# A change to a kernel

A Trainium2 kernel in Tile. Each change is traced through the code before it is run; then its result is given, and at the end why.

## The reference

~~~python
import numpy as np
import jax
import jax.numpy as jnp
def _softmax(x, axis=-1):
    return jax.nn.softmax(x, axis=axis)
def _gelu(x):
    return jax.nn.gelu(x, approximate=True)
def _silu(x):
    return jax.nn.silu(x)
def _sigmoid(x):
    return jax.nn.sigmoid(x)
def _layernorm(x, axis=-1, eps=1e-05):
    m = jnp.mean(x, axis=axis, keepdims=True)
    v = jnp.var(x, axis=axis, keepdims=True)
    return (x - m) / jnp.sqrt(v + eps)
def _scatter_add(tgt, idx, src, axis=0):
    return tgt.at[idx].add(src)
def _segment_sum(src, seg, n):
    return jax.ops.segment_sum(src, seg, n)
kernel_name = 'mk_xattn_ffn_d1_seqx_r4_c1189e'
def setup_inputs(seed: int=0):
    np.random.seed(seed)
    _w = jnp.asarray
    def _rec_inputs():
        import jax
        import jax.numpy as jnp
        _rk = jax.random.key(seed)
        x = -0.0003929 + 0.9999 * jax.random.normal(jax.random.fold_in(_rk, 1), (16, 112, 256), jnp.float32)
        _lenS = 112 - jax.random.randint(jax.random.fold_in(_rk, 7), (16,), 0, max(1, 112 // 4) + 1, jnp.int32)
        _lenS2 = 375 - jax.random.randint(jax.random.fold_in(_rk, 8), (16,), 0, max(1, 375 // 4) + 1, jnp.int32)
        _ctx_1024P = jax.random.normal(jax.random.fold_in(_rk, 11), (16, 16, 256), jnp.float32)
        _ctx_1024c = jax.random.dirichlet(jax.random.fold_in(_rk, 511), 0.3 * jnp.ones((16,), jnp.float32), (16, 375))
        _ctx_1024t = jnp.einsum('bsk,bkd->bsd', _ctx_1024c, _ctx_1024P)
        _ctx_1024t = _ctx_1024t * jax.lax.rsqrt(jnp.mean(jnp.square(_ctx_1024t)) + 1e-12) * 0.953939
        ctx_1024 = 2.81802e-05 + 1.00001 * (_ctx_1024t + 0.3 * jax.random.normal(jax.random.fold_in(_rk, 611), (16, 375, 256), jnp.float32))
        return (x, ctx_1024)
    x, ctx_1024 = _rec_inputs()
    def _L0_xattn_setup():
        import jax, jax.numpy as jnp
        import numpy as np
        DIM = 256
        B, TQ, TK = (8, 512, 512)
        key = jax.random.key(seed)
        ks = jax.random.split(key, 8)
        s = 1.0 / np.sqrt(DIM)
        return {'texto': jax.random.normal(ks[0], (B, TQ, DIM), dtype=jnp.float32), 'imagen': jax.random.normal(ks[1], (B, TK, DIM), dtype=jnp.float32), 'Wq': jax.random.normal(ks[2], (DIM, DIM), dtype=jnp.float32) * s, 'bq': jnp.zeros((DIM,), dtype=jnp.float32), 'Wk': jax.random.normal(ks[3], (DIM, DIM), dtype=jnp.float32) * s, 'bk': jnp.zeros((DIM,), dtype=jnp.float32), 'Wv': jax.random.normal(ks[4], (DIM, DIM), dtype=jnp.float32) * s, 'bv': jnp.zeros((DIM,), dtype=jnp.float32)}
    _L0_xattn_all = _L0_xattn_setup()
    _L0_xattn_in = {k: v for k, v in _L0_xattn_all.items() if k in ('Wq', 'bq', 'Wk', 'bk', 'Wv', 'bv')}
    del _L0_xattn_all
    def _L0_ffn_setup():
        import jax, jax.numpy as jnp
        import numpy as np
        B, S, H = (2, 256, 256)
        E, F = (8, 1024)
        GATE_TEMP = 0.1
        key = jax.random.key(seed)
        ks = jax.random.split(key, 6)
        s_h = 1.0 / np.sqrt(H)
        s_f = 1.0 / np.sqrt(F)
        return {'hidden_states': jax.random.normal(ks[0], (B, S, H), dtype=jnp.float32), 'w_router': jax.random.normal(ks[1], (H, E), dtype=jnp.float32) * s_h, 'w_gating': jax.random.normal(ks[2], (H, E), dtype=jnp.float32) * s_h, 'w_gate': jax.random.normal(ks[3], (E, H, F), dtype=jnp.float32) * s_h, 'w_up': jax.random.normal(ks[4], (E, H, F), dtype=jnp.float32) * s_h, 'w_down': jax.random.normal(ks[5], (E, F, H), dtype=jnp.float32) * s_f}
    _L0_ffn_all = _L0_ffn_setup()
    _L0_ffn_in = {k: v for k, v in _L0_ffn_all.items() if k in ('w_router', 'w_gating', 'w_gate', 'w_up', 'w_down')}
    del _L0_ffn_all
    return {'x': x, 'ctx_1024': ctx_1024, 'L0_xattn_Wq': _L0_xattn_in['Wq'], 'L0_xattn_bq': _L0_xattn_in['bq'], 'L0_xattn_Wk': _L0_xattn_in['Wk'], 'L0_xattn_bk': _L0_xattn_in['bk'], 'L0_xattn_Wv': _L0_xattn_in['Wv'], 'L0_xattn_bv': _L0_xattn_in['bv'], 'L0_ffn_w_router': _L0_ffn_in['w_router'], 'L0_ffn_w_gating': _L0_ffn_in['w_gating'], 'L0_ffn_w_gate': _L0_ffn_in['w_gate'], 'L0_ffn_w_up': _L0_ffn_in['w_up'], 'L0_ffn_w_down': _L0_ffn_in['w_down']}
def reference(x, ctx_1024, L0_xattn_Wq, L0_xattn_bq, L0_xattn_Wk, L0_xattn_bk, L0_xattn_Wv, L0_xattn_bv, L0_ffn_w_router, L0_ffn_w_gating, L0_ffn_w_gate, L0_ffn_w_up, L0_ffn_w_down):
    import jax
    import jax.numpy as jnp
    def _L0_xattn_ref(texto, imagen, Wq, bq, Wk, bk, Wv, bv):
        import jax, jax.numpy as jnp
        import numpy as np
        DIM = 256
        B, TQ, TK = (8, 512, 512)
        q = texto @ Wq + bq
        k = imagen @ Wk + bk
        v = imagen @ Wv + bv
        scale = 1.0 / jnp.sqrt(jnp.asarray(texto.shape[-1], dtype=q.dtype))
        scores = jnp.einsum('bqd,bkd->bqk', q, k) * scale
        attn = jax.nn.softmax(scores, axis=-1)
        return jnp.einsum('bqk,bkd->bqd', attn, v)
    def _L0_ffn_ref(hidden_states, w_router, w_gating, w_gate, w_up, w_down):
        import jax, jax.numpy as jnp
        import numpy as np
        B, S, H = (2, 256, 256)
        E, F = (8, 1024)
        GATE_TEMP = 0.1
        x = hidden_states
        router_probs = jax.nn.softmax(jnp.einsum('bsh,he->bse', x, w_router), axis=-1)
        gate_weights = jax.nn.softmax(jnp.einsum('bsh,he->bse', x, w_gating) / GATE_TEMP, axis=-1)
        g = jnp.einsum('bsh,ehf->ebsf', x, w_gate)
        u = jnp.einsum('bsh,ehf->ebsf', x, w_up)
        h = jax.nn.silu(g) * u
        expert_out = jnp.einsum('ebsf,efh->ebsh', h, w_down)
        cw = router_probs * gate_weights
        cw = cw / (jnp.sum(cw, axis=-1, keepdims=True) + 1e-09)
        out = jnp.einsum('ebsh,bse->bsh', expert_out, cw)
        return out
    x = x + _L0_xattn_ref(_layernorm(x, axis=-1), ctx_1024, L0_xattn_Wq, L0_xattn_bq, L0_xattn_Wk, L0_xattn_bk, L0_xattn_Wv, L0_xattn_bv)
    x = x + _L0_ffn_ref(_layernorm(x, axis=-1), L0_ffn_w_router, L0_ffn_w_gating, L0_ffn_w_gate, L0_ffn_w_up, L0_ffn_w_down)
    return x
_drawn_inputs = setup_inputs
def setup_inputs(seed=0):
    import zlib
    import numpy as np
    out = dict(_drawn_inputs(seed))
    spreads = {'L0_xattn_bq': (0.0, 0.312), 'L0_xattn_bk': (0.0, 0.8), 'L0_xattn_bv': (0.0, 0.1)}
    factors = {}
    for name, (base, spread) in spreads.items():
        noise = np.random.default_rng([zlib.crc32(name.encode()), seed]).standard_normal(out[name].shape)
        drawn = base * np.exp(spread * noise) if base else spread * noise
        out[name] = jnp.asarray(drawn.astype(out[name].dtype))
    for name, factor in factors.items():
        out[name] = (out[name] * factor).astype(out[name].dtype)
    return out
~~~

## The kernel

This version passes the check below.

~~~python
from contextlib import ExitStack
import concourse.bass as bass
import concourse.tile as tile
from concourse import mybir
from concourse.masks import make_identity
from concourse._compat import with_exitstack
F32 = mybir.dt.float32
FR = mybir.dt.float32r
AF = mybir.ActivationFunctionType
ALU = mybir.AluOpType
ET = mybir.EngineType
AX = mybir.AxisListType
PSUM = bass.MemoryType.PSUM
X_A11, X_A12, X_A22, X_S1, X_S2, X_S3, X_S4 = range(7)
W_B11, W_B22, W_B21, W_T1, W_T2, W_T3, W_T4 = range(7)
PROD = {
    1: (X_A11, W_B11),
    2: (X_A12, W_B21),
    3: (X_S4, W_B22),
    4: (X_A22, W_T4),
    5: (X_S1, W_T1),
    6: (X_S2, W_T2),
    7: (X_S3, W_T3),
}
@with_exitstack
def kernel_body(
    ctx: ExitStack,
    tc: tile.TileContext,
    x: bass.AP,
    cx: bass.AP,
    Wq: bass.AP,
    bq: bass.AP,
    Wk: bass.AP,
    bk: bass.AP,
    Wv: bass.AP,
    bv: bass.AP,
    w_router: bass.AP,
    w_gating: bass.AP,
    w_gate: bass.AP,
    w_up: bass.AP,
    w_down: bass.AP,
    out: bass.AP,
):
    nc = tc.nc
    P = 128
    B, TQ, D = x.shape
    TK = cx.shape[1]
    E, _, FF = w_gate.shape
    KC = D // P
    NJ = FF // (2 * P)
    NT = B * TQ
    KT = 125
    NK = TK // KT
    G = 4
    GT = G * TQ
    NH = 2
    HT = NT // NH
    HB = B // NH
    N = HT // 2
    NTT = HT // P
    SCALE = 1.0 / 16.0
    EPS = 1e-5
    out_f = out.rearrange("b t d -> (b t) d")
    cpool = ctx.enter_context(tc.tile_pool(name="const", bufs=1))
    fpool = ctx.enter_context(tc.tile_pool(name="ffn", bufs=2))
    apool = ctx.enter_context(tc.tile_pool(name="attn", bufs=2))
    spool = ctx.enter_context(tc.tile_pool(name="small", bufs=3))
    pspool = ctx.enter_context(tc.tile_pool(name="ps", bufs=1, space=PSUM))
    def f(t):
        return t.bitcast(F32)
    def psum(tag, name):
        return pspool.tile([P, 512], F32, tag=tag, name=name)
    TAGS_ALL = ["a", "A", "B", "C", "D0", "D1", "D2", "D3"]
    tags = {"list": TAGS_ALL, "n": 0}
    def psa(shape, name):
        t = psum(tags["list"][tags["n"] % len(tags["list"])], name)
        tags["n"] += 1
        n = 1
        for s in shape[1:]:
            n *= s
        v = t[: shape[0], :n]
        if len(shape) == 3:
            v = v.rearrange("p (a b) -> p a b", a=shape[1])
        return v
    ident = cpool.tile([P, P], F32, name="ident")
    make_identity(nc, ident)
    nhalf = cpool.tile([P, G], F32, name="nhalf")
    nc.vector.memset(nhalf, -0.5)
    warm = cpool.tile([P, G], F32, name="warm")
    nc.scalar.activation(warm, nhalf, AF.Exp)
    xs_hi = [cpool.tile([P, N], FR, name=f"xs_hi{i}") for i in range(7)]
    xs_lo = [cpool.tile([P, N], FR, name=f"xs_lo{i}") for i in range(7)]
    x1T = cpool.tile([P, KC, HT], F32, name="x1T")
    acc = [cpool.tile([P, D], F32, name=f"acc{t}") for t in range(NT // P)]
    cw = cpool.tile([P, NT // P, E], F32, name="cw")
    wv_sb = cpool.tile([P, KC, D], F32, name="wv_sb")
    m_sb = cpool.tile([P, KC, D], F32, name="m_sb")
    r_sb = cpool.tile([P, KC], F32, name="r_sb")
    bv_b = cpool.tile([P, D], F32, name="bv_b")
    v_b = cpool.tile([P, D], F32, name="v_b")
    bqk_b = cpool.tile([P, 1], F32, name="bqk_b")
    wr = cpool.tile([P, KC, 2 * E], F32, name="wr")
    xg = {}
    ctxs = {}
    def load_x(g):
        t = apool.tile([TQ, G, D], F32, tag="xg", name=f"xg{g}", bufs=3)
        nc.sync.dma_start(t, x[g * G : (g + 1) * G].rearrange("b t d -> t b d"))
        xg[g] = t
    def load_ctx(b, pool=apool, tag="ctx", bufs=2):
        t = pool.tile([KT, NK, D], F32, tag=tag, name=f"ctx{b}", bufs=bufs)
        nc.sync.dma_start(t, cx[b].rearrange("(c p) d -> p c d", p=KT))
        ctxs[b] = t
    wn = fpool.tile([P, 2, KC, D], F32, tag="hhi", name="wn", bufs=4)
    wT = fpool.tile([P, 2, KC, D], F32, tag="hlo", name="wT", bufs=4)
    bk_c = spool.tile([P, KC], F32, tag="bk_c", name="bk_c", bufs=1)
    b_b = fpool.tile([P, 2, D], F32, tag="dhi", name="b_b", bufs=2)
    bkb = cpool.tile([P, KC, P], F32, name="bkb")
    def load_weights():
        nc.scalar.dma_start(wn[:, 0], Wq.rearrange("(c p) d -> p c d", p=P))
        nc.sync.dma_start(wn[:, 1], Wk.rearrange("(c p) d -> p c d", p=P))
        with nc.allow_non_contiguous_dma(reason="bias columns"):
            nc.scalar.dma_start(bk_c, bk.rearrange("(c p) -> p c", p=P))
        for i, b in enumerate((bq, bk)):
            nc.scalar.dma_start(
                b_b[:, i], b.rearrange("(o d) -> o d", o=1).to_broadcast([P, D])
            )
        nc.scalar.dma_start(bv_b, bv.rearrange("(o d) -> o d", o=1).to_broadcast([P, D]))
        nc.scalar.dma_start(wv_sb, Wv.rearrange("(c p) d -> p c d", p=P))
        nc.scalar.dma_start(wr[:, :, :E], w_router.rearrange("(c p) e -> p c e", p=P))
        nc.scalar.dma_start(wr[:, :, E:], w_gating.rearrange("(c p) e -> p c e", p=P))
    def turn_weights():
        for s in range(2):
            for j in range(KC):
                ps = psa([P, D], f"ps_w{s}{j}")
                for i in range(KC):
                    nc.tensor.transpose(
                        ps[:, i * P : (i + 1) * P], wn[:, s, i, j * P : (j + 1) * P], ident
                    )
                nc.scalar.copy(wT[:, s, j, :], ps)
    def join_weights():
        for i in range(KC):
            ps = psa([P, D], f"ps_m{i}")
            for j in range(KC):
                nc.tensor.matmul(
                    ps, wT[:, 0, j, i * P : (i + 1) * P], wT[:, 1, j, :],
                    start=(j == 0), stop=(j == KC - 1),
                )
            nc.scalar.copy(m_sb[:, i, :], ps)
    def join_biases():
        junk = apool.tile([P, D], F32, tag="junk", name="junkb", bufs=1)
        for i in range(KC):
            nc.vector.tensor_tensor_reduce(
                out=junk, in0=wn[:, 1, i, :], in1=b_b[:, 0], scale=1.0, scalar=0.0,
                op0=ALU.mult, op1=ALU.add, accum_out=r_sb[:, i : i + 1],
            )
        nc.vector.tensor_tensor_reduce(
            out=junk, in0=b_b[:, 1], in1=b_b[:, 0], scale=1.0, scalar=0.0,
            op0=ALU.mult, op1=ALU.add, accum_out=bqk_b,
        )
        ps = psa([P, D], "ps_vb")
        for j in range(KC):
            nc.tensor.matmul(
                ps, bkb[:, j, :], wT[:, 0, j, :], start=(j == 0), stop=(j == KC - 1)
            )
        nc.vector.tensor_copy(v_b, ps)
    qkT = {}
    cs = {}
    def attn_group(g):
        xt = xg[g]
        st = spool.tile([TQ, G, nc.vector.BN_STATS_DIM], F32, tag="st4", name=f"sta{g}", bufs=2)
        mv = spool.tile([TQ, G, nc.vector.BN_AGGR_DIM], F32, tag="mv4", name=f"mva{g}", bufs=2)
        rs = spool.tile([TQ, G], F32, tag="rs4", name=f"rsa{g}", bufs=2)
        for i in range(G):
            if i % 2 == 0:
                yield "rest", 1
            nc.vector.bn_stats(st[:, i, :], xt[:, i, :])
            nc.vector.bn_aggr(mv[:, i, :], st[:, i, :])
        nc.vector.tensor_scalar_add(rs, mv[:, :, 1], EPS)
        nc.gpsimd.tensor_tensor(rs, rs, nhalf[:TQ, :G], op=ALU.pow)
        xn = apool.tile([TQ, G, D], F32, tag="xn", name=f"xn{g}", bufs=1)
        for i in range(G):
            if i % 2 == 0:
                yield "rest", 1
            nc.vector.tensor_scalar(
                xn[:, i, :], xt[:, i, :], mv[:, i, 0:1], rs[:, i : i + 1],
                op0=ALU.subtract, op1=ALU.mult,
            )
            nc.gpsimd.tensor_add(xt[:, i, :], xt[:, i, :], bv_b[:TQ])
        xnT = apool.tile([P, KC, GT], F32, tag="xnT", name=f"xnT{g}", bufs=1)
        c = spool.tile([TQ, G], F32, tag="c", name=f"c{g}", bufs=2)
        junk = apool.tile([TQ, D], F32, tag="junk", name=f"junk{g}", bufs=1)
        for k in range(KC):
            yield "end", None
            ps = psa([P, GT], f"ps_xT{g}_{k}")
            for i in range(G):
                nc.tensor.transpose(
                    ps[:, i * TQ : (i + 1) * TQ], xn[:, i, k * P : (k + 1) * P], ident[:TQ, :TQ]
                )
            nc.scalar.copy(xnT[:, k, :], ps)
        qk = apool.tile([P, KC, GT], F32, tag="qkT", name=f"qkT{g}")
        for m in range(KC):
            yield "end", None
            ps = psa([P, GT], f"ps_qk{g}_{m}")
            for k in range(KC):
                nc.tensor.matmul(
                    ps, m_sb[:, k, m * P : (m + 1) * P], xnT[:, k, :],
                    start=(k == 0), stop=(k == KC - 1),
                )
            nc.scalar.activation(qk[:, m, :], ps, AF.Identity, bias=r_sb[:, m : m + 1])
            for i in range(2 * m, 2 * m + 2):
                nc.vector.tensor_tensor_reduce(
                    out=junk, in0=xn[:, i, :], in1=v_b[:TQ], scale=1.0, scalar=0.0,
                    op0=ALU.mult, op1=ALU.add, accum_out=c[:, i : i + 1],
                )
        nc.vector.tensor_scalar(c, c, bqk_b[:TQ], None, op0=ALU.add)
        cs[g] = c
        qkT[g] = qk
    def attn_batch(b, spread):
        g, i = divmod(b, G)
        ct = ctxs[b]
        if spread:
            t = apool.tile([P, KC, TK], F32, tag="ctT", name=f"ctT{b}", bufs=1)
            ctT = [t[:, k, :] for k in range(KC)]
        else:
            ctT = [tmp("s", f"ctT{b}_{k}", 11)[:, :TK] for k in range(KC)]
        for k in range(KC):
            yield (("end", 1), ("mid", 0))[k]
            ps = psa([P, TK], f"ps_cT{b}_{k}")
            for c in range(NK):
                nc.tensor.transpose(
                    ps[:, c * KT : (c + 1) * KT], ct[:, c, k * P : (k + 1) * P], ident[:KT, :KT]
                )
            if k == 0 or spread:
                nc.scalar.copy(ctT[k], ps)
            else:
                nc.vector.tensor_copy(ctT[k], ps)
        yield "end", 0
        while g not in qkT:
            yield "end", 0
        sc = psa([TQ, TK], f"ps_s{b}")
        for k in range(KC):
            nc.tensor.matmul(
                sc, qkT[g][:, k, i * TQ : (i + 1) * TQ], ctT[k],
                start=(k == 0), stop=(k == KC - 1),
            )
        if spread:
            yield "head", 1
        mx = spool.tile([TQ, 1], F32, tag="mx", name=f"mx{b}")
        nc.vector.reduce_max(mx, sc, axis=AX.X)
        cb = cs[g][:, i : i + 1]
        nc.vector.tensor_scalar(mx, mx, cb, None, op0=ALU.add)
        nb = spool.tile([TQ, 1], F32, tag="nb", name=f"nb{b}")
        nc.vector.tensor_scalar(nb, cb, mx, SCALE, op0=ALU.subtract, op1=ALU.mult)
        yield "act", 1
        p = apool.tile([TQ, TK], F32, tag="p", name=f"p{b}")
        l = spool.tile([TQ, 1], F32, tag="l", name=f"l{b}")
        nc.scalar.activation(p, sc, AF.Exp, bias=nb, scale=SCALE, accum_out=l)
        if spread:
            nc.scalar.activation(warm, nhalf, AF.Silu)
        yield "end", 1
        pT = apool.tile([KT, NK, TQ], F32, tag="pT", name=f"pT{b}")
        ps = psa([KT, NK, TQ], f"ps_pT{b}")
        for c in range(NK):
            nc.tensor.transpose(ps[:, c, :], p[:, c * KT : (c + 1) * KT], ident[:TQ, :TQ])
        if spread:
            yield "act", 0
        nc.scalar.copy(pT, ps)
        rl = spool.tile([TQ, 1], F32, tag="rl", name=f"rl{b}")
        nc.vector.reciprocal(rl, l)
        yield "mid", 0
        aT = apool.tile([P, KC, TQ], F32, tag="aT", name=f"aT{b}", bufs=2)
        ps = psa([P, KC, TQ], f"ps_aT{b}")
        for k in range(KC):
            for c in range(NK):
                nc.tensor.matmul(
                    ps[:, k, :], ct[:, c, k * P : (k + 1) * P], pT[:, c, :],
                    start=(c == 0), stop=(c == NK - 1),
                )
        nc.scalar.copy(aT, ps)
        yield "end", 1
        po = psa([TQ, D], f"ps_o{b}")
        for k in range(KC):
            nc.tensor.matmul(po, aT[:, k, :], wv_sb[:, k, :], start=(k == 0), stop=(k == KC - 1))
        if spread:
            yield "rest", 0
        x1 = apool.tile([TQ, D], F32, tag="x1", name=f"x1_{b}", bufs=2)
        nc.vector.scalar_tensor_tensor(
            x1, po, rl, xg[g][:, i, :], op0=ALU.mult, op1=ALU.add
        )
        t0 = b * TQ
        while t0 < (b + 1) * TQ:
            tt, p0 = divmod(t0, P)
            n = min(P - p0, (b + 1) * TQ - t0)
            nc.sync.dma_start(acc[tt][p0 : p0 + n, :], x1[t0 - b * TQ : t0 - b * TQ + n, :])
            t0 += n
        st = spool.tile([TQ, nc.vector.BN_STATS_DIM], F32, tag="st1", name=f"stb{b}")
        mv = spool.tile([TQ, nc.vector.BN_AGGR_DIM], F32, tag="mv1", name=f"mvb{b}")
        nc.vector.bn_stats(st, x1)
        nc.vector.bn_aggr(mv, st)
        rs = spool.tile([TQ, 1], F32, tag="rs1", name=f"rsb{b}")
        nc.vector.tensor_scalar_add(rs, mv[:, 1:2], EPS)
        nc.gpsimd.tensor_tensor(rs, rs, nhalf[:TQ, :1], op=ALU.pow)
        yield "tail", 0
        x1n = apool.tile([TQ, D], F32, tag="x1n", name=f"x1n{b}", bufs=2)
        nc.vector.tensor_scalar(x1n, x1, mv[:, 0:1], rs, op0=ALU.subtract, op1=ALU.mult)
        yield "mid", 1
        ps = psa([P, KC, TQ], f"ps_x1T{b}")
        for k in range(KC):
            nc.tensor.transpose(ps[:, k, :], x1n[:, k * P : (k + 1) * P], ident[:TQ, :TQ])
        cols = slice((b % HB) * TQ, (b % HB + 1) * TQ)
        nc.scalar.copy(x1T[:, :, cols], ps)
    def blocks_of_x(c0, c1):
        return [x1T[:, k, s * N + c0 : s * N + c1] for s in range(2) for k in range(KC)]
    def split_x(i, src, c0, c1, eng):
        nc.scalar.copy(xs_hi[i][:, c0:c1], src)
        eng.tensor_sub(xs_lo[i][:, c0:c1], src, f(xs_hi[i][:, c0:c1]))
    def logits(h, ps, j):
        for k in range(KC):
            nc.tensor.matmul(
                ps[:, j, :], x1T[:, k, j * P : (j + 1) * P], wr[:, k, :],
                start=(k == 0), stop=(k == KC - 1),
            )
    def route(h):
        yield "mid", 1
        ps = psa([P, NTT, 2 * E], f"ps_lg{h}")
        for j in range(NTT):
            logits(h, ps, j)
        yield "tail", 1
        lg = spool.tile([P, NTT, 2, E], F32, tag="lg", name=f"lg{h}", bufs=1)
        nc.vector.tensor_copy(lg, ps.rearrange("p j (s e) -> p j s e", s=2))
        mx = spool.tile([P, NTT, 2], F32, tag="lmx", name=f"lmx{h}", bufs=1)
        nc.vector.reduce_max(mx, lg, axis=AX.X)
        nc.vector.tensor_sub(lg, lg, mx.unsqueeze(3).to_broadcast([P, NTT, 2, E]))
        yield "act", 0
        nc.scalar.activation(lg[:, :, 0, :], lg[:, :, 0, :], AF.Exp)
        nc.scalar.activation(lg[:, :, 1, :], lg[:, :, 1, :], AF.Exp, scale=10.0)
        yield "rest", 1
        sm = spool.tile([P, NTT, 2], F32, tag="lsm", name=f"lsm{h}", bufs=1)
        nc.vector.reduce_sum(sm, lg, axis=AX.X)
        nc.vector.reciprocal(sm, sm)
        nc.vector.tensor_mul(lg, lg, sm.unsqueeze(3).to_broadcast([P, NTT, 2, E]))
        yield "rest", 1
        pr = spool.tile([P, NTT, E], F32, tag="lpr", name=f"lpr{h}", bufs=1)
        nc.vector.tensor_mul(pr, lg[:, :, 0, :], lg[:, :, 1, :])
        ps_ = spool.tile([P, NTT], F32, tag="lps", name=f"lps{h}", bufs=1)
        nc.vector.reduce_sum(ps_, pr, axis=AX.X)
        nc.vector.tensor_scalar_add(ps_, ps_, 1e-9)
        nc.vector.reciprocal(ps_, ps_)
        nc.vector.tensor_mul(
            cw[:, h * NTT : (h + 1) * NTT, :], pr, ps_.unsqueeze(2).to_broadcast([P, NTT, E])
        )
    steps = [(h, e, j, m) for h in range(NH) for e in range(E) for j in range(NJ) for m in range(2)]
    wts = {}
    wds = {}
    raws = {}
    def load_raw(n):
        if n >= len(steps) or n in raws:
            return
        h, e, j, m = steps[n]
        src = (w_gate, w_up)[m]
        fs = slice(2 * j * P, (2 * j + 2) * P)
        raw = fpool.tile([P, 4, P], F32, tag="raw", name=f"raw{n}", bufs=4)
        nc.sync.dma_start(
            raw.rearrange("p (k s) f -> p k (s f)", k=KC),
            src[e, :, fs].rearrange("(k p) f -> p k f", p=P),
        )
        rd = None
        if m == 1:
            rd = fpool.tile([P, 2, D], F32, tag="rawd", name=f"rawd{n}", bufs=2)
            nc.sync.dma_start(rd, w_down[e, fs, :].rearrange("(s p) d -> p s d", p=P))
        raws[n] = (raw, rd)
    def load_t(n):
        if n >= len(steps):
            return
        load_raw(n)
        raw = raws[n][0]
        b12, b11, b22, b21 = (raw[:, i, :] for i in range(4))
        tt = fpool.tile([P, 4, P], F32, tag="tt", name=f"tt{n}", bufs=2)
        t1, t2, t3, t4 = (tt[:, i, :] for i in range(4))
        nc.gpsimd.tensor_sub(t1, b12, b11)
        nc.gpsimd.tensor_sub(t3, b22, b12)
        nc.gpsimd.tensor_sub(t2, b22, t1)
        nc.gpsimd.tensor_sub(t4, b21, t2)
        hi = fpool.tile([P, 7, P], FR, tag="whi", name=f"whi{n}", bufs=3)
        lo = fpool.tile([P, 7, P], FR, tag="wlo", name=f"wlo{n}", bufs=3)
        wts[n] = (hi, lo)
        tts[n] = tt
    def wparts(n):
        return ((slice(0, 3), raws[n][0][:, 1:4]), (slice(3, 7), tts[n]))
    def load_hi(n, part):
        if n < len(steps):
            d, w = wparts(n)[part]
            nc.scalar.copy(wts[n][0][:, d], w)
    def load_lo(n):
        if n < len(steps) and n not in ready:
            ready.add(n)
            for d, w in wparts(n):
                nc.gpsimd.tensor_sub(wts[n][1][:, d], w, f(wts[n][0][:, d]))
    ready = set()
    tts = {}
    def load_d(n):
        rd = raws[n][1]
        dhi = fpool.tile([P, 2, D], FR, tag="dhi", name=f"dhi{n}", bufs=2)
        dlo = fpool.tile([P, 2, D], FR, tag="dlo", name=f"dlo{n}", bufs=2)
        nc.scalar.copy(dhi, rd)
        nc.gpsimd.tensor_sub(dlo, rd, f(dhi))
        wds[n] = (dhi, dlo)
    PASSES = ((0, 0), (0, 1), (1, 0))
    downs = []
    banks = {}
    done = {}
    def down_group():
        n, h, e, fi, t, hs, first, last = downs.pop(0)
        if (h, e) not in banks:
            banks[(h, e)] = {}
        bk_ = banks[(h, e)]
        opening = t // 2 not in bk_
        if opening:
            gather(t // 2)
            bk_[t // 2] = psum(f"D{t // 2}", f"pd{h}_{e}_{t // 2}")
        pd = bk_[t // 2][:, (t % 2) * D : (t % 2 + 1) * D]
        for s, (a, w) in enumerate(PASSES):
            nc.tensor.matmul(
                pd, hs[a][:, t * P : (t + 1) * P], wds[n][w][:, fi, :],
                start=(opening and s == 0), stop=(last and s == 2), skip_group_check=True,
            )
        if last:
            done.setdefault(t // 2, []).append((h, e, t, pd))
    def gather(bank, aside=False):
        if len(done.get(bank, ())) < min(2, NTT - 2 * bank):
            return
        for h, e, t, pd in done.pop(bank):
            tt = h * NTT + t
            w = cw[:, tt, e : e + 1]
            if aside:
                y = fpool.tile([P, D], F32, tag="y", name=f"y{h}_{e}_{t}", bufs=2)
                nc.scalar.activation(y, pd, AF.Copy, scale=w)
                nc.gpsimd.tensor_add(acc[tt], acc[tt], y)
            else:
                nc.vector.scalar_tensor_tensor(
                    acc[tt], pd, w, acc[tt], op0=ALU.mult, op1=ALU.add
                )
            if e == E - 1:
                nc.sync.dma_start(out_f[tt * P : (tt + 1) * P, :], acc[tt])
    def prod(n, ps, i, start, stop):
        xi, wi = PROD[i]
        for s, (w, a) in enumerate(PASSES):
            nc.tensor.matmul(
                ps, wts[n][w][:, wi, :], (xs_hi, xs_lo)[a][xi],
                start=(start and s == 0), stop=(stop and s == 2), skip_group_check=True,
            )
    KEEP = 6
    def unwritten(d):
        n, _, _, fi, t = d[:5]
        halves = ((0,), (0, 1), (1,))[(t > 2) + (t > 3)]
        return n == newest[0] and any(f"hlo{T}{1 - fi}" in carry for T in halves)
    newest = [None]
    owed = [0]
    def fill(k, old_only=False):
        owed[0] += k
        while owed[0] and len(downs) > KEEP and not unwritten(downs[0]) and not (
            old_only and downs[0][0] == newest[0]
        ):
            down_group()
            owed[0] -= 1
        if len(downs) <= KEEP:
            owed[0] = 0
    sg = {}
    def tmp(tag, n, bufs=1):
        return fpool.tile([P, N], F32, tag=tag, name=f"{tag}_{n}", bufs=bufs)
    def silu(n, blk, src):
        s = tmp("s", f"{n}s", 11) if blk == (0, 0) else src
        nc.scalar.activation(s, src, AF.Silu)
        sg[blk] = s
    carry = {}
    def finish(*names):
        for name in names:
            if name in carry:
                carry.pop(name)()
    def parts(hid, blk):
        T, F = blk
        return [t[:, T * N : (T + 1) * N] for t in hid[F]]
    def keep_hidden(hid, blk):
        hi, lo = parts(hid, blk)
        s = sg[blk]
        nc.scalar.copy(hi, s)
        carry["hlo%d%d" % blk] = lambda: nc.vector.tensor_sub(lo, s, f(hi))
    def put_off(hid, blk, src):
        s = sg[blk]
        hi, lo = parts(hid, blk)
        carry["hf%d%d" % blk] = lambda: nc.vector.tensor_mul(s, s, src)
        carry["hhi%d%d" % blk] = lambda: nc.scalar.copy(hi, s)
        carry["hlo%d%d" % blk] = lambda: nc.vector.tensor_sub(lo, s, f(hi))
    waiting = []
    def offer(place, kind):
        for it in waiting:
            if it[1][0] == place and it[1][1] in (kind, None):
                it[1] = next(it[0], None)
                if it[1] is None:
                    waiting.remove(it)
                return
    def background(gen):
        waiting.append([gen, next(gen)])
    def step(n, new_x=None):
        h, e, j, m = steps[n]
        up = m == 1
        load_raw(n + 3)
        load_t(n + 2)
        load_lo(n + 1)
        if up:
            hid = [
                (
                    fpool.tile([P, HT], FR, tag="hhi", name=f"hhi{n}_{F}", bufs=4),
                    fpool.tile([P, HT], FR, tag="hlo", name=f"hlo{n}_{F}", bufs=4),
                )
                for F in range(2)
            ]
        def renew(*blocks):
            if new_x:
                for k in blocks:
                    new_x(k)
        pa, pb, pc = (psum(t, f"p{t}{n}")[:, :N] for t in "ABC")
        finish("hf10", "hf01", "lo_S3")
        if up:
            finish("hlo11")
            gather(1)
        offer("head", m)
        prod(n, pa, 1, True, False)
        v1 = tmp("v1", n, 2)
        nc.scalar.copy(v1, pa)
        finish("silu01", "hhi10", "hhi01")
        offer("act", m)
        renew("A11")
        prod(n, pb, 6, True, False)
        w16 = tmp("s", f"{n}w", 11)
        nc.vector.tensor_add(w16, v1, pb)
        if up:
            finish("hlo10")
            newest[0] = n
            finish("lo_A11")
        else:
            finish("hlo00", "hlo01")
            gather(2, True)
        load_hi(n + 2, 0)
        renew("S2")
        prod(n, pc, 5, True, False)
        fill(1, not up)
        prod(n, pa, 2, False, True)
        if up:
            nc.vector.tensor_mul(sg[(0, 0)], sg[(0, 0)], pa)
            load_hi(n + 2, 1)
            load_d(n)
            renew("S1")
        else:
            silu(n, (0, 0), pa)
            gather(3, True)
            load_hi(n + 2, 1)
        prod(n, pb, 7, False, False)
        u3 = tmp("s", f"{n}u", 11)
        nc.vector.tensor_add(u3, v1, pb)
        c22 = u3
        nc.vector.tensor_add(c22, u3, pc)
        offer("rest", m)
        fill(2)
        offer("mid", m)
        fill(1)
        if up:
            keep_hidden(hid, (0, 0))
            renew("A12")
        else:
            gather(0)
            silu(n, (1, 1), c22)
        prod(n, pb, 4, False, True)
        c21 = tmp("s", f"{n}c", 11)
        nc.vector.tensor_add(c21, v1, pb)
        if up:
            nc.vector.tensor_mul(sg[(1, 1)], sg[(1, 1)], c22)
            keep_hidden(hid, (1, 1))
            finish("lo_S1")
            offer("tail", m)
            renew("S3", "A22")
        else:
            silu(n, (1, 0), c21)
            offer("tail", m)
        fill(2)
        prod(n, pc, 3, False, True)
        c12 = w16
        nc.vector.tensor_add(c12, w16, pc)
        fill(1)
        offer("end", m)
        renew("S4")
        if up:
            for blk, src in (((1, 0), c21), ((0, 1), c12)):
                put_off(hid, blk, src)
        else:
            carry["silu01"] = lambda: silu(n, (0, 1), c12)
        if up:
            T_OF = (range(0, 3), range(4, NTT), range(3, 4))
            order = [(0, t) for t in T_OF[0]]
            order += [(1, t) for t in T_OF[1]]
            order += [(0, t) for t in T_OF[1]] + [(0, 3)]
            order += [(1, t) for t in T_OF[0]] + [(1, 3)]
            seen = set()
            for F, t in order:
                last = j == NJ - 1 and t in seen
                seen.add(t)
                downs.append((n, h, e, 1 - F, t, hid[F], j == 0, last))
    ctx.enter_context(tc.manual_schedule(engines={ET.PE, ET.DVE, ET.Activation, ET.Pool}))
    V, GP = nc.vector, nc.gpsimd
    def go(gen, n=1):
        for _ in range(n):
            next(gen, None)
    def ctx_early(b):
        load_ctx(b, fpool, ("hhi", "hlo")[b % 2], 4)
    FIRST = HB + 2
    start = [max(0, 2 * b - 2) for b in range(FIRST)]
    load_x(0)
    load_weights()
    for b in range(5):
        ctx_early(b)
    load_x(1)
    load_x(2)
    groups = {0: attn_group(0)}
    batches = {}
    at = [0] * FIRST
    def batch(b, n=1):
        if at[b] == 0:
            batches[b] = attn_batch(b, False)
            next(batches[b])
        go(batches[b], n)
        at[b] += n
    def tick(t, order=(3, 4, 2, 5, 6, 0, 1, 8, 7)):
        for s in order:
            for b in range(FIRST):
                if t - start[b] == s == at[b] and not (b >= HB and s == 8):
                    batch(b)
        for b in range(5, FIRST):
            if t == start[b] - 4:
                ctx_early(b)
    go(groups[0], 3)
    nc.vector.tensor_copy(bkb, bk_c.unsqueeze(2).to_broadcast([P, KC, P]))
    turn_weights()
    go(groups[0], 2)
    batch(0, 2)
    go(groups[0], 2)
    join_weights()
    batch(1, 2)
    join_biases()
    batch(2, 2)
    go(groups[0], 2)
    batch(0)
    batch(1)
    batch(3, 2)
    a_sum = []
    for tag in ("whi", "wlo"):
        t = fpool.tile([P, 2, N], F32, tag=tag, name=f"sx{tag}", bufs=3)
        a_sum += [t[:, 0, :], t[:, 1, :]]
    def sums(b, eng):
        c0 = (b - HB // 2) * TQ
        c1 = c0 + TQ
        a11, a12, a21, a22 = blocks_of_x(c0, c1)
        s1, s2, s3, s4 = (t[:, c0:c1] for t in a_sum)
        nc.vector.tensor_add(s1, a21, a22)
        nc.vector.tensor_sub(s2, s1, a11)
        split_x(X_S2, s2, c0, c1, eng)
        nc.vector.tensor_sub(s3, a11, a21)
        split_x(X_S1, s1, c0, c1, eng)
        nc.vector.tensor_sub(s4, a12, s2)
        split_x(X_S3, s3, c0, c1, eng)
        split_x(X_A22, a22, c0, c1, eng)
        split_x(X_S4, s4, c0, c1, eng)
    groups[1], groups[2], last = attn_group(1), None, start[HB - 1] + 8
    for t in range(3, last - 1):
        tick(t, (6, 4, 2, 0, 8) if t == last - 2 else (3, 4, 2, 5, 6, 0, 1, 8, 7))
        go(groups[1], {3: 3, 4: 2, 5: 1, 6: 1, 7: 2}.get(t, 0))
        if t == 8:
            groups[2] = attn_group(2)
        if 8 <= t <= 15:
            go(groups[2], 2 if t == 8 else 1)
        if t in (6, 8):
            load_t(t // 2 - 3)
        if t in (9, 11):
            load_hi(t // 2 - 4, 0)
            load_hi(t // 2 - 4, 1)
        if t == 10:
            load_lo(0)
        if t == 11:
            load_x(3)
        if t in (12, 14):
            i = t // 2 - 6
            split_x((X_A11, X_A12)[i], blocks_of_x(0, N)[i], 0, N, GP)
        if t in (last - 5, last - 3):
            sums(HB - 4 + (t - last + 5) // 2, GP)
    tick(last - 1, (3, 5, 4, 6))
    sums(HB - 2, GP)
    tick(last - 1, (7,))
    tick(last, (8,))
    sums(HB - 1, V)
    tick(last)
    tags["list"] = ["a"]
    def second_half():
        for b, place in ((HB + 1, ("mid", 0)), (HB, ("rest", 1))):
            yield place
            yield from batches[b]
        for b in range(FIRST, B):
            if b + 1 < B:
                load_ctx(b + 1)
            yield from attn_batch(b, True)
        yield from route(1)
        yield from sums_later()
    def sums_later():
        a11, a12, a21, a22 = blocks_of_x(0, N)
        for i in range(2):
            t = apool.tile([P, KC, GT], F32, tag="qkT", name=f"sx{i}b")
            a_sum[2 * i], a_sum[2 * i + 1] = t[:, 0, :], t[:, 1, :]
        s1, s2, s3, s4 = a_sum
        for o, u, v, op in (
            (s1, a21, a22, ALU.add), (s2, s1, a11, ALU.subtract),
            (s3, a11, a21, ALU.subtract), (s4, a12, s2, ALU.subtract),
        ):
            if o is not s2 and o is not s4:
                yield "rest", 1
            nc.gpsimd.tensor_tensor(o, u, v, op=op)
    def new_x(name):
        a11, a12, a21, a22 = blocks_of_x(0, N)
        s1, s2, s3, s4 = a_sum
        i, src = {
            "A11": (X_A11, a11), "A12": (X_A12, a12), "A22": (X_A22, a22), "S1": (X_S1, s1),
            "S2": (X_S2, s2), "S3": (X_S3, s3), "S4": (X_S4, s4),
        }[name]
        nc.scalar.copy(xs_hi[i], src)
        if name in ("A11", "S1", "S3"):
            carry["lo_" + name] = lambda: V.tensor_sub(xs_lo[i], src, f(xs_hi[i]))
        else:
            GP.tensor_sub(xs_lo[i], src, f(xs_hi[i]))
    load_ctx(FIRST)
    per_half = len(steps) // NH
    for n in range(len(steps)):
        if n == 0:
            background(route(0))
            background(second_half())
            background(attn_group(3))
        assert not (waiting and n == per_half - 1)
        step(n, new_x if n == per_half - 1 else None)
    KEEP = 0
    finish("hf10", "hf01", "hlo11", "hhi10", "hhi01", "hlo00", "hlo10", "hlo01")
    while downs:
        down_group()
        for bank in range(4):
            gather(bank)
_INS = [
    "x", "ctx_1024", "L0_xattn_Wq", "L0_xattn_bq", "L0_xattn_Wk", "L0_xattn_bk", "L0_xattn_Wv",
    "L0_xattn_bv", "L0_ffn_w_router", "L0_ffn_w_gating", "L0_ffn_w_gate", "L0_ffn_w_up",
    "L0_ffn_w_down",
]
_OUTS = [((16, 112, 256), "float32")]
def kernel(**inputs):
    import numpy as _np
    import concourse.bacc as _bacc
    import concourse.tile as _tile
    from concourse import mybir as _mybir
    from concourse.bass_utils import run_bass_kernel_spmd as _run
    nc = _bacc.Bacc("TRN2", target_bir_lowering=False, num_devices=1)
    arrays, args = {}, []
    for name in _INS:
        a = _np.ascontiguousarray(inputs[name])
        arrays[f"in_{name}_dram"] = a
        args.append(
            nc.dram_tensor(
                f"in_{name}_dram", a.shape, _mybir.dt.from_np(a.dtype), kind="ExternalInput"
            ).ap()
        )
    for i, (shape, dtype) in enumerate(_OUTS):
        dt = _mybir.dt.from_np(_np.dtype(dtype))
        args.append(nc.dram_tensor(f"out_{i}_dram", shape, dt, kind="ExternalOutput").ap())
    with _tile.TileContext(nc) as tc:
        kernel_body(tc, *args)
    r = _run(nc, [arrays], core_ids=[0])
    got = tuple(r.results[0][f"out_{i}_dram"] for i in range(len(_OUTS)))
    return got[0]
~~~

## The check

Each version is built for the chip and then run in the instruction-level simulator with its race detector on. The run must end, and the outputs must be finite and agree with the reference within bounds. A version can fail by a data race, a semaphore race, a deadlock, NaN or inf, wrong values, a read of memory that it has not written, or a refusal by the build. The simulator fills memory that was never written with NaN and refuses most reads of bytes that still belong to an earlier tile. Tile gives a tile its slot at its first write; tiles of one tag take their slots in the order in which the code first writes them, while other ready work may be reordered; a deadlock over slots is found when the kernel is built.

## Change 1, to the kernel above

~~~diff
--- before.py
+++ after.py
@@ -560,6 +560,7 @@
         nc.vector.tensor_add(u3, v1, pb)
         c22 = u3
         nc.vector.tensor_add(c22, u3, pc)
+        crowded = any(it[1] == ("rest", 0) for it in waiting)
         offer("rest", m)
         fill(2)
         offer("mid", m)
@@ -568,7 +569,7 @@
             keep_hidden(hid, (0, 0))
             renew("A12")
         else:
-            gather(0)
+            gather(0, crowded)
             silu(n, (1, 1), c22)
         prod(n, pb, 4, False, True)
         c21 = tmp("s", f"{n}c", 11)
@@ -736,8 +737,11 @@
     load_ctx(FIRST)
     per_half = len(steps) // NH
     for n in range(len(steps)):
+        if n == 4:
+            waiting.insert(0, None)
+            background(route(0))
+            waiting[0] = waiting.pop()
         if n == 0:
-            background(route(0))
             background(second_half())
             background(attn_group(3))
         assert not (waiting and n == per_half - 1)
~~~

### Trace

1. Hunks in order.
   - Hunk 1 adds `crowded`, a Python bool over `waiting`. It touches no memory.
   - Hunk 2 turns `gather(0)` into `gather(0, crowded)`. It touches PSUM bank D0, tag `y` (2 slots), `acc` and `cw`.
   - Hunk 3 starts `route(0)` at n == 4, at the front of `waiting`, instead of at n == 0. It moves the reads of `x1T` and `wr`, one PSUM tile of tag `a`, the small tags `lg` to `lps`, and the write of `cw[:, 0:7, :]`.

2. Hunk 1: entries are `[gen, (place, kind)]`, and `it[1] == ("rest", 0)` compares tuples. The temporary `None` in `waiting` exists only in the n == 4 block before `step`, and `background` does not walk the list. `waiting[0] = waiting.pop()` evaluates the pop first, so route replaces `None`. No Python error arises.

3. Hunk 2: can the aside path misbehave? It reads PSUM by `nc.scalar.activation(y, pd, AF.Copy, scale=w)`, a legal ScalarE read with a [P,1] scale. Then `nc.gpsimd.tensor_add(acc[tt], acc[tt], y)` touches SBUF only, as the PSUM page of the Trainium skill requires of GpSimd. Bank 0 yields two `y` tiles. A third `y` waits for a Pool add that precedes it in code order and needs only work emitted earlier: the ACT write of its `y` and the earlier accesses to `acc[tt]`. That closes without a cycle.

4. Hunk 3, is `cw` written before its first read? Route's places are mid/1, tail/1, act/0, rest/1, rest/1. Being first in the list, route takes step 5 mid, step 5 tail, step 6 act, step 7 rest and step 9 rest. The `cw` write is thus emitted in step 9.
   Readers need `last` entries, appended at the end of step 7 (j = 3). Then `downs` holds 6 + 14 = 20. Step 8 issues 7: six old entries and index 0 of the new ones. Step 9 issues indices 1 to 7, and index 6, (0,4), is the first `last`. The first gather with data is `gather(2, True)` in step 10. The write comes one step earlier, so this order holds.

5. Is `x1T` still half 0's when the logits read it? `x1T` is one [P, 2, 896] tile, and each batch writes `cols = slice((b % HB) * TQ, ...)`. Batch 9 writes columns 112 to 223, the columns of batch 1. So the emission time of batch 9's last stage matters.

6. Position of batch 9 when the steps begin: start[9] = 16 and last = 20. Ticks 16, 17, 18, 19, 20 run s = 0, 1, 2, 3, 4, since each printed order contains the needed s. So at[9] = 5. The first call makes one extra `next`, leaving the generator at its sixth yield, `"mid", 0` before `aT`.

7. `second_half` by steps, now first in the list until n == 4:
   - Step 0, mid/0: runs `aT`, yields end/1.
   - Step 1, end/1: runs `po`, `x1` and statistics, yields tail/0.
   - Step 2, tail/0: runs `x1n`, yields mid/1.
   - Step 3, mid/1: the transposes, then `nc.scalar.copy(x1T[:, :, cols], ps)` into columns 112 to 223.
   Route's logits, `x1T[:, k, j * P : (j + 1) * P]`, are emitted at step 5 mid. With route started at n == 0 they were emitted at step 1 mid, ahead of that copy.

8. Does anything restore the old columns? No other write to them stands between steps 3 and 5. `xs_hi` and `xs_lo` were split earlier, so the expert products still use batch 1. Only routing reads batch 9. Batch 8 is not yet harmful: its rest/1 falls at step 5, then route takes step 5 mid, so its copy comes at step 7, after the logits.

9. How does it show? Write then read in code order is a tracked dependence, so the read is ordered and sees written, finite data of the same live tile. No race, NaN or stale-slot refusal follows. `cw` for 112 tokens comes from another batch's normalised rows. With `scale=10.0` in the gating softmax, the expert mix differs grossly, and those output rows are wrong.

10. Remaining places: the tag `a` tile of route is taken at step 5 mid and copied out at step 5 tail, with no offer between. Attention group 3 takes rest at steps 1, 3, 11, 13 instead of 1, 9, 11, 13, so its completion is not delayed and the `assert` before the last step of the half gains no new pressure.

11. Weighing: the `cw` order and the aside gather close. The overwrite of `x1T` columns 112 to 223 before the logits is fixed by emission order on every schedule. The forecast is a run that ends with finite but wrong values in batch 1.

Verdict before the run: it gives wrong values (chance of passing: 4 in 100).

### Result

The version gave wrong values.

~~~text
output 0 (16, 112, 256): relative error 1.465e-01 (under 2e-2 is asked for); farthest at (1, 82, 71): -2.3370749950408936 for 1.2984936237335205
~~~

## Trying a fix

Steps 5, 7 and 9 found this fault. The farthest point (1, 82, 71) lies in batch 1, whose `x1T` columns batch 9 overwrote before `logits`; the error is 1.465e-01 against 2e-2. The logits must be read before step 3; only the softmax work may wait.

~~~diff
--- before.py
+++ after.py
@@ -738,9 +738,10 @@
     per_half = len(steps) // NH
     for n in range(len(steps)):
-        if n == 4:
-            waiting.insert(0, None)
+        if n == 2:
+            parked = waiting.pop(0)
+        if n == 6:
+            waiting.insert(0, parked)
+        if n == 0:
             background(route(0))
-            waiting[0] = waiting.pop()
-        if n == 0:
             background(second_half())
             background(attn_group(3))
~~~

Logits and the copy to `lg` fall in step 1, before batch 9's copy at step 3. Parking leaves the exponentials at step 6 and the `cw` write at step 9, one step before its first gather. No `a` tile is held while parked. Batch 8 now finishes at step 5, so `second_half` runs earlier and should end near step 51, before the assert at 63. The shifted schedule and its slot order are the remaining risk, a small one. Chance of passing: 88 in 100.

The patched version passed the check.

The run confirms the patch, though not on a chip. It cures the fault: `logits` again reads batch 1's columns first. Given up is the delay of the logits, their copy to `lg`, the maximum and the subtraction, while the exponentials and the work after them stay late. The cause's "must be read before step 3" is false: a front start at step 3 takes that mid offer and defers the copy. By recount `second_half` ends at step 55, not "near step 51", as batch 12 waits for group 3.

## Why change 1 failed

The deciding rule comes from the code: a read takes the last write before it in program order, and Tile keeps that order faithfully. No race or stale slot was there to report.

The same copy into wrapped columns stands in the original passing kernel, where `route(0)`, started first at step 0, emitted its logits at step 1. A chip would be harmed too by the change, since the built program itself orders the overwrite before the read.

The trace in hindsight. The forecast before the first run was right. Steps 5 to 7 decided it: the column wrap, batch 9's parked position at its sixth yield, and its copy at step 3 against logits at step 5. The recounts of those steps hold, as does that of step 4: the `cw` write in step 9 against a first useful gather in step 10. The failing message does not test the aside gather of step 3 separately, but the patched version keeps `gather(0, crowded)`, so its run gives no sign against that step.

To carry over. When a reader of a buffer reused by later batches is started later, find the step at which the next batch writes the same columns, and check that the read is still emitted before it.
